# A change to a kernel

A Trainium2 kernel in Tile for eight cores. Each change is traced through the code before it is run; then its result is given, and at the end why.

## The reference

~~~python
import numpy as np
import jax
import jax.numpy as jnp
def _softmax(x, axis=-1):
    return jax.nn.softmax(x, axis=axis)
def _gelu(x):
    return jax.nn.gelu(x, approximate=True)
def _silu(x):
    return jax.nn.silu(x)
def _sigmoid(x):
    return jax.nn.sigmoid(x)
def _layernorm(x, axis=-1, eps=1e-05):
    m = jnp.mean(x, axis=axis, keepdims=True)
    v = jnp.var(x, axis=axis, keepdims=True)
    return (x - m) / jnp.sqrt(v + eps)
def _scatter_add(tgt, idx, src, axis=0):
    return tgt.at[idx].add(src)
def _segment_sum(src, seg, n):
    return jax.ops.segment_sum(src, seg, n)
kernel_name = 'mk_flamingo_gated_d1_seqx_r4_a6f72b'
def setup_float32(seed: int=0):
    np.random.seed(seed)
    _w = jnp.asarray
    def _rec_inputs():
        import jax
        import jax.numpy as jnp
        _rk = jax.random.key(0)
        x = -7.109e-05 + 0.9999 * jax.random.normal(jax.random.fold_in(_rk, 1), (4, 512, 512), jnp.float32)
        _lenS = 512 - jax.random.randint(jax.random.fold_in(_rk, 7), (4,), 0, max(1, 512 // 4) + 1, jnp.int32)
        _lenS2 = 512 - jax.random.randint(jax.random.fold_in(_rk, 8), (4,), 0, max(1, 512 // 4) + 1, jnp.int32)
        _ctx_512P = jax.random.normal(jax.random.fold_in(_rk, 11), (4, 16, 128), jnp.float32)
        _ctx_512c = jax.random.dirichlet(jax.random.fold_in(_rk, 511), 0.3 * jnp.ones((16,), jnp.float32), (4, 512))
        _ctx_512t = jnp.einsum('bsk,bkd->bsd', _ctx_512c, _ctx_512P)
        _ctx_512t = _ctx_512t * jax.lax.rsqrt(jnp.mean(jnp.square(_ctx_512t)) + 1e-12) * 0.953939
        ctx_512 = 2.81802e-05 + 1.00001 * (_ctx_512t + 0.3 * jax.random.normal(jax.random.fold_in(_rk, 611), (4, 512, 128), jnp.float32))
        _g = jax.random.normal(jax.random.fold_in(_rk, 9001), (2, 1), jnp.float32)
        _g = jnp.sign(_g) * jnp.maximum(jnp.abs(_g), 1.0) + (_g == 0) * 1.0
        g_xattn = _g[0]
        g_ffn = _g[1]
        return (x, ctx_512, g_xattn, g_ffn)
    x, ctx_512, g_xattn, g_ffn = _rec_inputs()
    def _L0_xattn_setup():
        import jax, jax.numpy as jnp
        import numpy as np
        EPS = 1e-06
        IMAGE_DIMS = 512
        key = jax.random.key(0)
        k1, k2, k3 = jax.random.split(key, 3)
        B, I, J, D = (16, 512, 512, 128)
        p = jax.random.normal(k1, (B, I, J), dtype=jnp.float32)
        k_v = jax.random.normal(k2, (B, J, D), dtype=jnp.float32)
        W_k = jax.random.normal(k3, (D, D), dtype=jnp.float32) * (1.0 / np.sqrt(D))
        b_k = jnp.zeros((D,), dtype=jnp.float32)
        ln_gamma = jnp.ones((J,), dtype=jnp.float32)
        ln_beta = jnp.zeros((J,), dtype=jnp.float32)
        return {'p': p, 'k_v': k_v, 'W_k': W_k, 'b_k': b_k, 'ln_gamma': ln_gamma, 'ln_beta': ln_beta}
    _L0_xattn_all = _L0_xattn_setup()
    _L0_xattn_in = {k: v for k, v in _L0_xattn_all.items() if k in ('W_k', 'b_k', 'ln_gamma', 'ln_beta')}
    del _L0_xattn_all
    def _L0_ffn_setup():
        import jax, jax.numpy as jnp
        import numpy as np
        B, S, H = (2, 256, 512)
        E, K, F = (8, 2, 352)
        N_SHARED = 2
        FS = F * N_SHARED
        ROUTED_SCALE = 1.0
        def _swiglu_mlp(x, wg, wu, wd):
            return jax.nn.silu(x @ wg.T) * (x @ wu.T) @ wd.T
        key = jax.random.key(0)
        ks = jax.random.split(key, 8)
        def w(k, shape, fan_in):
            return jax.random.normal(k, shape, jnp.float32) * (1.0 / np.sqrt(fan_in))
        return {'hidden_states': jax.random.normal(ks[0], (B, S, H), jnp.float32), 'gate_weight': w(ks[1], (E, H), H), 'w_gate': w(ks[2], (E, F, H), H), 'w_up': w(ks[3], (E, F, H), H), 'w_down': w(ks[4], (E, H, F), F), 'sw_gate': w(ks[5], (FS, H), H), 'sw_up': w(ks[6], (FS, H), H), 'sw_down': w(ks[7], (H, FS), FS)}
    _L0_ffn_all = _L0_ffn_setup()
    _L0_ffn_in = {k: v for k, v in _L0_ffn_all.items() if k in ('gate_weight', 'w_gate', 'w_up', 'w_down', 'sw_gate', 'sw_up', 'sw_down')}
    del _L0_ffn_all
    return {'x': x, 'ctx_512': ctx_512, 'g_xattn': g_xattn, 'g_ffn': g_ffn, 'L0_xattn_W_k': _L0_xattn_in['W_k'], 'L0_xattn_b_k': _L0_xattn_in['b_k'], 'L0_xattn_ln_gamma': _L0_xattn_in['ln_gamma'], 'L0_xattn_ln_beta': _L0_xattn_in['ln_beta'], 'L0_ffn_gate_weight': _L0_ffn_in['gate_weight'], 'L0_ffn_w_gate': _L0_ffn_in['w_gate'], 'L0_ffn_w_up': _L0_ffn_in['w_up'], 'L0_ffn_w_down': _L0_ffn_in['w_down'], 'L0_ffn_sw_gate': _L0_ffn_in['sw_gate'], 'L0_ffn_sw_up': _L0_ffn_in['sw_up'], 'L0_ffn_sw_down': _L0_ffn_in['sw_down']}
def reference_float32(x, ctx_512, g_xattn, g_ffn, L0_xattn_W_k, L0_xattn_b_k, L0_xattn_ln_gamma, L0_xattn_ln_beta, L0_ffn_gate_weight, L0_ffn_w_gate, L0_ffn_w_up, L0_ffn_w_down, L0_ffn_sw_gate, L0_ffn_sw_up, L0_ffn_sw_down):
    import jax
    import jax.numpy as jnp
    def _L0_xattn_ref(p, k_v, W_k, b_k, ln_gamma, ln_beta):
        import jax, jax.numpy as jnp
        import numpy as np
        EPS = 1e-06
        IMAGE_DIMS = 512
        kv = k_v @ W_k.T + b_k
        out = jnp.einsum('bij,bjd->bid', p, kv)
        scale = IMAGE_DIMS ** (-0.5)
        sim = jnp.einsum('bid,bjd->bij', out, kv) * scale
        mu = jnp.mean(sim, axis=-1, keepdims=True)
        var = jnp.var(sim, axis=-1, keepdims=True)
        sim = (sim - mu) * jax.lax.rsqrt(var + EPS) * ln_gamma + ln_beta
        attn = jax.nn.softmax(sim, axis=-1)
        return attn
    def _L0_ffn_ref(hidden_states, gate_weight, w_gate, w_up, w_down, sw_gate, sw_up, sw_down):
        import jax, jax.numpy as jnp
        import numpy as np
        B, S, H = (2, 256, 512)
        E, K, F = (8, 2, 352)
        N_SHARED = 2
        FS = F * N_SHARED
        ROUTED_SCALE = 1.0
        def _swiglu_mlp(x, wg, wu, wd):
            return jax.nn.silu(x @ wg.T) * (x @ wu.T) @ wd.T
        b, s, h = hidden_states.shape
        x = hidden_states.reshape(-1, h)
        T = x.shape[0]
        logits = x.astype(jnp.float32) @ gate_weight.astype(jnp.float32).T
        scores = jax.nn.softmax(logits, axis=-1)
        topk_w, topk_idx = jax.lax.top_k(scores, K)
        topk_w = topk_w / (jnp.sum(topk_w, axis=-1, keepdims=True) + 1e-20)
        topk_w = topk_w * ROUTED_SCALE
        cw = jnp.zeros((T, E), jnp.float32).at[jnp.arange(T)[:, None], topk_idx].add(topk_w)
        g = jax.nn.silu(jnp.einsum('th,efh->tef', x, w_gate)) * jnp.einsum('th,efh->tef', x, w_up)
        expert_out = jnp.einsum('tef,ehf->teh', g, w_down)
        y = jnp.einsum('te,teh->th', cw, expert_out).reshape(b, s, h)
        y = y + _swiglu_mlp(x, sw_gate, sw_up, sw_down).reshape(b, s, h)
        return y
    x = x + jnp.tanh(g_xattn[0]) * _L0_xattn_ref(_layernorm(x, axis=-1), ctx_512, L0_xattn_W_k, L0_xattn_b_k, L0_xattn_ln_gamma, L0_xattn_ln_beta)
    x = x + jnp.tanh(g_ffn[0]) * _L0_ffn_ref(_layernorm(x, axis=-1), L0_ffn_gate_weight, L0_ffn_w_gate, L0_ffn_w_up, L0_ffn_w_down, L0_ffn_sw_gate, L0_ffn_sw_up, L0_ffn_sw_down)
    return x
_drawn_inputs = setup_float32
def setup_float32(seed=0):
    import zlib
    import numpy as np
    out = dict(_drawn_inputs(seed))
    spreads = {'L0_xattn_b_k': (0.0, 2.0),
     'L0_xattn_ln_gamma': (1.0, 0.6),
     'L0_xattn_ln_beta': (0.0, 2.0)}
    factors = {'ctx_512': 3.975, 'L0_xattn_W_k': 8.0}
    for name, (base, spread) in spreads.items():
        noise = np.random.default_rng([zlib.crc32(name.encode()), seed]).standard_normal(out[name].shape)
        drawn = base * np.exp(spread * noise) if base else spread * noise
        out[name] = jnp.asarray(drawn.astype(out[name].dtype))
    for name, factor in factors.items():
        out[name] = (out[name] * factor).astype(out[name].dtype)
    return out
def setup_inputs():
    return {k: jnp.asarray(v).astype(jnp.bfloat16) for k, v in setup_float32(0).items()}
def reference(**inputs):
    out = reference_float32(**{k: v.astype(jnp.float32) for k, v in inputs.items()})
    return jax.tree.map(lambda v: v.astype(jnp.bfloat16), out)
~~~

## The kernel

This version passes the check below. Parts that the changes do not touch are left out, as marked.

~~~python
from concourse import bass, mybir
from concourse.libnrt import (
    PhysicalAddress,
    get_dma_mask_from_physical,
    logical_to_physical_core_id,
)
F32 = mybir.dt.float32
BF = mybir.dt.bfloat16
I32 = mybir.dt.int32
ALU = mybir.AluOpType
ACTF = mybir.ActivationFunctionType
AX = mybir.AxisListType
C8 = ("core_a", "core_b", "hbm")
E, CAP = 8, 128
ROUND = 128
FT = (128, 128, 96)
S512 = 512 ** -0.5
def input_shard_spec():
    return {
        "x": (("core_a", "core_b"), "hbm", None),
        "ctx_512": (("core_a", "core_b"), None, None),
        "L0_ffn_w_gate": (C8, None, None),
        "L0_ffn_w_up": (C8, None, None),
        "L0_ffn_w_down": (C8, None, None),
        "L0_ffn_sw_gate": ("hbm", ("core_a", "core_b")),
        "L0_ffn_sw_up": ("hbm", ("core_a", "core_b")),
        "L0_ffn_sw_down": (("core_a", "core_b"), "hbm"),
    }
def flat(ap):
    n = len(ap.shape) - 1
    names = " ".join("abcd"[:n])
    return ap.rearrange(f"p {names} -> p ({names})") if n > 1 else ap
def flat8(ap):
    n = len(ap.shape) - 2
    names = " ".join("abcd"[:n])
    return ap.rearrange(f"p r {names} -> p r ({names})") if n > 1 else ap
def kernel(tc, ins, outs):
    with tc.sbuf_pool(name="sb", bufs=1) as sb, tc.psum_pool(name="pm", bufs=1) as pmm, tc.manual_schedule():
        body(tc, ins, outs[0], sb, pmm)
def body(tc, ins, out, sb, pmm):
    nc = tc.nc
    V, S, G, PE, SP = nc.vector, nc.scalar, nc.gpsimd, nc.tensor, nc.sync
    def tile(shape, dt, name):
        return sb.tile(shape, dt, name=name)
    mm = [pmm.tile([128, 512], F32, name=f"mm{i}") for i in range(5)]
    tw = pmm.tile([128, 512], F32, name="tw")
    acc = [pmm.tile([128, 512], F32, name=f"acc{i}") for i in range(2)]
    turn = [0]
    def bank():
        turn[0] += 1
        return mm[turn[0] % 5]
    def bf(t):
        return t[:].bitcast(BF)
    x_sb = tile([128, 2, 512], BF, "x_sb")
# ... lines 55 to 61 left out
    sd_sb = tile([128, 352], BF, "sd_sb")
    wg_sb = tile([128, 3, 512], BF, "wg_sb")
    wu_sb = tile([128, 3, 512], BF, "wu_sb")
    wd_sb = tile([128, 4, 352], BF, "wd_sb")
# ... lines 66 to 68 left out
    SP.dma_start(out=su_sb[:], in_=ins["L0_ffn_sw_up"].rearrange("(p m) h -> p m h", m=4))
    SP.dma_start(out=gb[:, 0, :], in_=ins["L0_xattn_ln_gamma"][:].unsqueeze(0))
    SP.dma_start(out=gb[:, 1, :], in_=ins["L0_xattn_ln_beta"][:].unsqueeze(0))
    SP.dma_start(out=sd_sb[:], in_=ins["L0_ffn_sw_down"][:, :])
    for m in range(3):
        for dst, nm in ((wg_sb, "L0_ffn_w_gate"), (wu_sb, "L0_ffn_w_up")):
            SP.dma_start(out=dst[0:FT[m], m, :], in_=ins[nm][0, 128 * m:128 * m + FT[m], :])
    SP.dma_start(out=wd_sb[:], in_=ins["L0_ffn_w_down"][0].rearrange("(c p) f -> p c f", p=128))
    ident = tile([128, 128], BF, "ident")
    onesm = tile([128, 128], BF, "onesm")
# ... lines 79 to 86 left out
    iotab = tile([128, CAP], BF, "iotab")
    iotah = tile([128, 512], mybir.dt.float16, "iotah")
    gT = tile([128, 3, E * CAP], BF, "gT")
    yT = tile([128, 4, 512 + CAP], BF, "yT")
    xs = tile([128, 4, E * CAP], BF, "xs")
    mS = tile([128, 2, 352], BF, "mS")
    mSD = tile([128, 384], BF, "mSD")
    sb_su = tile([128, 3, 256], BF, "su")
    mG = [tile([128, 4, 2, fm], BF, f"mG{m}") for m, fm in enumerate(FT)]
    mD = [tile([128, 384], BF, f"mD{h}") for h in range(4)]
    aS = tile([128, 8, 2, 352], BF, "aS")
    aSD = tile([128, 8, 3, 128], BF, "aSD")
    aGt = [tile([128, 64 * fm + 128 - fm], BF, f"aG{m}") for m, fm in enumerate(FT)]
    aG = [t[:, 0:64 * fm].rearrange("p (r f) -> p r f", r=8) for t, fm in zip(aGt, FT)]
    aD = [tile([128, 8, 3, 128], BF, f"aD{h}") for h in range(4)]
    o_sb = tile([128, 4, 256], BF, "o_sb")
    o_all = tile([128, 4, 8, 256], BF, "o_all")
    V.memset(ident[:], 0.0)
    V.memset(nhalf[:], -0.5)
    V.memset(phalf[:], 0.5)
    V.memset(onesm[:], 1.0 / 512)
    V.memset(nonem[:], -1.0 / 512)
    V.memset(ones1[:], 1.0)
    V.memset(neg1[:], -1.0)
    V.memset(acc[0][96:128, 128:192], 0.0)
    V.memset(aGt[2][:, 64 * 96:], 0.0)
    for n in (3, 4, 1):
        V.memset(mm[n][:], 0.0)
    S.activation(warm[:], nhalf[:], ACTF.Exp)
    for n in (2, 0):
        S.activation(mm[n][:], nhalf[:, 0:1].to_broadcast([128, 512]), ACTF.Copy, scale=0.0)
    G.affine_select(out=ident[:], in_=ident[:], compare_op=ALU.not_equal, fill=1.0, base=0,
                    pattern=[[-1, 128]], channel_multiplier=1)
    G.dma_start(out=w_sb[:], in_=ins["L0_xattn_W_k"][:, :])
    G.dma_start(out=gx[:, 0:1], in_=ins["g_xattn"][:].unsqueeze(0).to_broadcast([128, 1]))
    G.dma_start(out=gx[:, 1:2], in_=ins["g_ffn"][:].unsqueeze(0).to_broadcast([128, 1]))
    G.dma_start(out=gw_sb[:], in_=ins["L0_ffn_gate_weight"][:, :])
    pieces = [(flat(mS[:]), flat8(aS[:]))] + [(flat(mG[m][:]), aG[m]) for m in range(3)] + \
        [(mD[h][:], flat8(aD[h][:])) for h in range(2)] + [(mSD[:], flat8(aSD[:]))] + \
        [(mD[h][:], flat8(aD[h][:])) for h in range(2, 4)]
    with tc.collective(replica_groups=[list(range(8))], shared_outs=[a for _, a in pieces] + [o_all[:]],
                       sems=len(pieces) + 6) as cc:
        def gather(n):
            m_, a_ = pieces[n]
            inc = cc.remote_dma_broadcast_einops(a_, m_, remote_sem=cc.sems[n], repeat="R p f -> S p R f")
            cc.wait_inc(cc.sems[n], inc, acquire=[a_])
        for _ in range(17):
            PE.matmul(acc[1][:, 0:128], onesm[:], ones1[:], start=True, stop=True)
        xT = tile([128, 4, 256], BF, "xT")
        p_x = [bf(bank()), bf(bank())]
        xv = x_sb[:].rearrange("p i (q m) -> p i m q", m=4)
        def x_T(u):
            for m in range(2):
                for i in range(2):
                    PE.transpose(p_x[u][:, m * 256 + i * 128:m * 256 + i * 128 + 128], xv[:, i, 2 * u + m, :], ident[:])
            (S.copy, V.tensor_copy)[u](xT[:, 2 * u:2 * u + 2, :].rearrange("p a b -> p (a b)"), p_x[u][:, 0:512])
        p_mean = bank()
        for m in range(4):
# ... lines 145 to 162 left out
        st = [tile([128, 6], F32, f"st{i}") for i in range(2)]
        mv = [tile([128, 2], F32, f"mv{i}") for i in range(2)]
        epsb = [tile([128, 1], F32, f"epsb{i}") for i in range(2)]
        m2 = [tile([128, 1], F32, f"m2{i}") for i in range(2)]
        nb = [tile([128, 1], F32, f"nb{i}") for i in range(2)]
        x_T(1)
        p_u, p_ac = mm[0], acc[0]
        PE.matmul(p_ac[:], a_sb[:], ctxcT[:], start=True, stop=True)
        acT = tile([128, 512], BF, "acT")
        V.tensor_copy(acT[:], p_ac[:])
        ngam, nbet = tile([128, 512], BF, "ngam"), mm[2]
        for m in range(4):
            PE.matmul(p_u[:, 0:256], ctxc[:, m, :], xT[:, m, :], start=(m == 0), stop=(m == 3))
        uT = tile([128, 256], BF, "uT")
        S.copy(uT[:], p_u[:, 0:256])
        p = bf(tw)
        for q, t in enumerate((sg_sb, su_sb)):
            for m in range(4):
                o = q * 352 + m * 88
                PE.transpose(p[:, o:o + 88], t[:, m, :], ident[0:88, 0:88])
        S.copy(mS[:].rearrange("c q (p m) -> c q m p", m=4), p[:, 0:704].rearrange("c (q m p) -> c q m p", q=2, m=4))
        gather(0)
        PE.matmul(mm[1][:], neg1[:], gb[:, 0, :], start=True, stop=True)
        S.copy(ngam[:], mm[1][:])
        def stats(i):
            V.bn_aggr(mv[i][:], st[i][:])
            V.tensor_scalar(epsb[i][:], mv[i][:, 1:2], 1e-5, 512e-6, ALU.add, ALU.mult)
        V.bn_stats(st[0][:], x_sb[:, 0, :])
        stats(0)
        V.bn_stats(st[1][:], x_sb[:, 1, :])
        stats(1)
        acTg = tile([128, 512], BF, "acTg")
        V.tensor_tensor(acTg[:], p_ac[:], ngam[:], ALU.mult)
        def gate_up_T(m, t):
            fm = FT[m]
            p = bf(t)
            for k in range(4):
                for q, w in enumerate((wg_sb, wu_sb)):
                    o = (k * 2 + q) * fm
                    PE.transpose(p[:, o:o + fm], w[0:fm, m, k * 128:(k + 1) * 128], ident[0:fm, 0:fm])
            return flat(mG[m][:]), p[:, 0:8 * fm]
        def down_T(src, dst, t, o):
            p = bf(t)
            for m, fm in enumerate(FT):
                PE.transpose(p[0:fm, o + m * 128:o + (m + 1) * 128], src[:, 128 * m:128 * m + fm], ident[:])
            return dst[:], p[:, o:o + 384]
        p_s = [mm[3], mm[4]]
        p_g = [mm[1], mm[0]]
        p_w = mm[3]
        turn[0] = 0
        def spin(n, t=p_w):
            for _ in range(n):
                PE.matmul(t[:], a_sb[:], acT[:], start=True, stop=True)
        def sims(t, w):
            for i in range(2):
                PE.matmul(t[i][:], uT[:, i * 128:(i + 1) * 128], w[:], start=True, stop=True)
        sims(p_s, acT)
        PE.matmul(nbet[:], neg1[:], gb[:, 1, :], start=True, stop=True)
        dG = [gate_up_T(m, (acc[1], tw)[m]) for m in range(2)]
        sims(p_g, acTg)
        dG.append(gate_up_T(2, acc[0]))
        zt = [tile([128, 512], F32, f"zt{i}") for i in range(2)]
        ssq = [tile([128, 1], F32, f"ssq{i}") for i in range(2)]
        sd = [tile([128, 1], F32, f"sd{i}") for i in range(2)]
        r = [tile([128, 1], F32, f"r{i}") for i in range(2)]
        for i in range(2):
            S.activation(xs[:, i, 0:512], p_s[i][:], ACTF.Square, scale=S512, accum_out=ssq[i][:])
        tg = tile([128, 2], F32, "tg")
        S.activation(tg[:], gx[:], ACTF.Tanh)
        tgx, tgf = tg[:, 0:1], tg[:, 1:2]
        for i in range(2):
            G.tensor_tensor(ssq[i][:], ssq[i][:], epsb[i][:], ALU.add)
            G.tensor_tensor(sd[i][:], ssq[i][:], phalf[:], ALU.pow)
            S.activation(zt[i][:], nbet[:], ACTF.Identity, scale=sd[i][:])
        V.tensor_copy(dG[0][0][:, 0:512], dG[0][1][:, 0:512])
        V.reciprocal(r[0][:], sd[0][:])
        V.tensor_copy(dG[0][0][:, 512:1024], dG[0][1][:, 512:1024])
        gather(1)
        for i in range(2):
            V.scalar_tensor_tensor(m2[i][:], tgx, 1.0 / 512, mv[i][:, 0:1], ALU.mult, ALU.add)
        for i in range(2):
            V.tensor_scalar(nb[i][:], m2[i][:], -S512, None, ALU.mult)
        G.affine_select(out=utri[:], in_=ones1[:], compare_op=ALU.is_gt, fill=0.0, base=0,
                        pattern=[[1, 128]], channel_multiplier=-1)
        G.iota(iota[:], pattern=[[1, 512]], base=0, channel_multiplier=0, allow_small_or_imprecise_dtypes=True)
        G.tensor_scalar_add(iotab[:], iota[:, 0:CAP], 1.0)
        G.tensor_copy(iotah[:], iota[:])
        ex = [tile([128, 512], F32, f"ex{i}") for i in range(2)]
# ... lines 251 to 261 left out
        def top(i):
            V.tensor_tensor_reduce(zt[i][:], p_g[i][:], zt[i][:], r[i][:], 3.0e38, ALU.add, ALU.min, nmx[i][:])
            S.activation(ex[i][:], zt[i][:], ACTF.Exp, scale=-1.0, bias=nmx[i][:], accum_out=sm[i][:])
        def ratio(i):
            V.reciprocal(rs[i][:], sm[i][:])
            V.tensor_mul(rs[i][:], rs[i][:], tgx)
        def residual(i):
            V.scalar_tensor_tensor(x2[:, i, :], ex[i][:], rs[i][:], x_sb[:, i, :], ALU.mult, ALU.add)
        def square(i):
            S.activation(xs[:, 2 + i, 0:512], x2[:, i, :], ACTF.Square, scale=S512, bias=nb[i][:], accum_out=var[i][:])
        def rstd(i):
            G.tensor_scalar(r2[i][:], var[i][:], 1e-5, None, ALU.add)
            G.tensor_tensor(r2[i][:], r2[i][:], nhalf[:], ALU.pow)
        def norm(i):
            V.tensor_scalar(xhi[:, i, :], x2[:, i, :], m2[i][:], r2[i][:], ALU.subtract, ALU.mult)
        def norm32(i):
            S.activation(ex[i][:], x2[:, i, :], ACTF.Identity, scale=r2[i][:], bias=nm[i][:])
        def shift(i):
            V.scalar_tensor_tensor(nm[i][:], m2[i][:], -1.0, r2[i][:], ALU.mult, ALU.mult)
        p_h = [bf(bank()), bf(bank())]
        def xhi_T(i):
            for k in range(4):
                PE.transpose(p_h[i][:, k * 128:(k + 1) * 128], xhi[:, i, k * 128:(k + 1) * 128], ident[:])
        def xh_evac(i):
            V.tensor_copy(xhT[:, :, i * 128:(i + 1) * 128],
                          p_h[i][:, 0:512].rearrange("p (k t) -> p k t", k=4))
        dD = [down_T(wd_sb[:, h, :], mD[h], acc[1], 384 * h) for h in range(2)]
        spin(4)
        top(0)
        V.reciprocal(r[1][:], sd[1][:])
        top(1)
        dSD = down_T(sd_sb, mSD, mm[2], 512)
        ratio(0)
        residual(0)
        square(0)
        spin(8)
        ratio(1)
        residual(1)
        square(1)
        V.tensor_copy(*dG[1])
        dD += [down_T(wd_sb[:, 2 + h, :], mD[2 + h], tw, 384 * h) for h in range(2)]
        gwT = tile([128, 4, 8], BF, "gwT")
        p_gw = bf(tw)[:, 1024 - 32:1024]
        for k in range(4):
            PE.transpose(p_gw[:, k * 8:(k + 1) * 8], gw_sb[:, k * 128:(k + 1) * 128], ident[0:8, 0:8])
        rstd(0)
        rstd(1)
        gather(2)
        shift(0)
        norm(0)
        xhi_T(0)
        norm32(0)
        S.copy(*dSD)
        xh_evac(0)
        shift(1)
        norm(1)
        norm32(1)
        S.activation(warm[:], var[1][:], ACTF.Silu)
        G.memset(gT[96:128, 2, :], 0.0)
        for h in range(4):
            G.memset(yT[:, h, :], 0.0)
        gs = tile([128, 6, 256], BF, "gs")
        aSDv = aSD[:].rearrange("p (c s) t h -> p s t c h", s=2)
        sl = [tile([128, 512], BF, f"sl{i}") for i in range(4)]
        nsl = [0]
        su = sb_su
        def silu(pg, rows):
            nsl[0] = (nsl[0] + 1) % 4
            o = sl[nsl[0]][0:rows, 0:pg.shape[1]]
            S.activation(o, pg[0:rows, :], ACTF.Silu)
            return o
        def shared(ft, i, between=None):
            n = FT[ft]
            b = bank()
            for q in range(2):
                if q and between:
                    between()
                for half in range(2):
                    o = q * 256 + half * 128
                    for k in range(4):
                        PE.matmul(b[0:n, o:o + 128], aS[:, 2 * k + half, q, ft * 128:ft * 128 + n],
                                  xhT[:, k, i * 128:(i + 1) * 128], start=(k == 0), stop=(k == 3))
            s_ = silu(b[:, 0:256], n)
            o = gs[0:n, 2 * ft:2 * ft + 2, i * 128:(i + 1) * 128]
            u = b[0:n, 256:512]
            eng = V
            if i == 1:
                S.copy(su[0:n, ft, :], u)
                u, eng = su[0:n, ft, :], G
            return lambda: eng.tensor_tensor(o, s_.rearrange("p (a b) -> p a b", a=2),
                                             u.rearrange("p (a b) -> p a b", a=2), ALU.mult)
        p_l = bf(bank())
        def xlo_T(i):
            for k in range(4):
                PE.transpose(p_l[:, i * 512 + k * 128:i * 512 + (k + 1) * 128], xlo[:, i, k * 128:(k + 1) * 128],
                             ident[:])
        def low(i):
            V.tensor_tensor(xlo[:, i, :], ex[i][:], xhi[:, i, :], ALU.subtract)
# ... lines 360 to 364 left out
        xh_evac(1)
        xlo_T(1)
        V.tensor_copy(xlT[:].rearrange("p k (i t) -> p i k t", i=2), p_l.rearrange("p (i k t) -> p i k t", i=2, k=4))
        V.tensor_copy(flat(gwT[:]), p_gw)
        mul10 = shared(1, 0)
        mul00()
        S.copy(*dG[2])
        gather(3)
        p_lg = acc[1][:, 400:416]
        for i in range(2):
            for n, src in enumerate((xhT, xlT)):
                for k in range(4):
                    PE.matmul(p_lg[:, i * 8:i * 8 + 8], src[:, k, i * 128:(i + 1) * 128], gwT[:, k, :],
                              start=(n == 0 and k == 0), stop=(n == 1 and k == 3))
        mul20 = shared(2, 0)
        lg = tile([128, 2, 8], F32, "lg")
        V.tensor_copy(flat(lg[:]), p_lg)
        m8 = tile([128, 2, 8], F32, "m8")
        i8 = tile([128, 2, 8], mybir.dt.uint32, "i8")
# ... lines 384 to 388 left out
        es = els[:, 0]
        iota8 = iota[:, 0:8].unsqueeze(1).unsqueeze(1).to_broadcast([128, 2, 2, 8])
        pick = i8[:, :, 0:2].rearrange("p i s -> p s i").unsqueeze(3).to_broadcast([128, 2, 2, 8])
        for q, op in enumerate((ALU.is_equal, ALU.is_gt)):
            V.tensor_tensor(els[:, q], iota8, pick, op)
# ... lines 394 to 397 left out
        th = tile([128, 2, 8], F32, "th")
        S.activation(flat(th[:]), flat(dd[:]), ACTF.Tanh, scale=0.5)
        mul10()
        p_pos = acc[1][:, 416:448]
        def positions():
            PE.matmul(p_pos[:, 0:8], utri[:], mx2[:, 0, 0, :], start=True, stop=True)
            PE.matmul(p_pos[:, 8:16], ones1[:], mx2[:, 0, 0, :], start=True, stop=False)
            PE.matmul(p_pos[:, 8:16], utri[:], mx2[:, 1, 0, :], start=False, stop=True)
            for i in range(2):
                PE.matmul(p_pos[:, 16:32], ones1[:], mx2[:, i].rearrange("p a b -> p (a b)"),
                          start=(i == 0), stop=(i == 1))
        mul01 = shared(0, 1, positions)
        mul11 = shared(1, 1)
        P = tile([128, 2, 8, CAP], BF, "P")
        pc = p_pos[:, 0:16].rearrange("p (i e) -> p i e", i=2)
        pmb = tile([128, 2, 8], BF, "pmb")
        V.scalar_tensor_tensor(pmb[:], pc, 1.0, mx2[:, :, 0, :], ALU.add, ALU.mult)
        pmf = tile([128, 8], F32, "pmf")
        V.scalar_tensor_tensor(pmf[:], pc[:, 1, :], 1.0, mx2[:, 1, 0, :], ALU.add, ALU.mult)
        tab = tile([1, 24], I32, "tab")
        V.tensor_scalar(tab[:, 0:8], p_pos[0:1, 16:24], 1.0, float(ROUND), ALU.max, ALU.min)
        S.copy(*dD[0])
        S.copy(*dD[1])
        for i, hf in ((0, 0), (1, 0), (0, 1)):
            if hf:
                mul20()
            V.tensor_tensor(P[:, i, 4 * hf:4 * hf + 4], iotab[:].unsqueeze(1).to_broadcast([128, 4, CAP]),
                            pmb[:, i, 4 * hf:4 * hf + 4].unsqueeze(2).to_broadcast([128, 4, CAP]), ALU.is_equal)
        for e in range(4, 8):
            G.tensor_scalar(P[:, 1, e, :], iotab[:], pmf[:, e:e + 1], None, ALU.is_equal)
        pos = tile([128, 32], F32, "pos")
        over = tile([1, 1], F32, "over")
        pv = pos[:, 0:16].rearrange("p (i e) -> p i e", i=2)
        el = tile([128, 2, 8], F32, "el")
        hm = tile([128, 2, 8], F32, "hm")
        gather(4)
        gather(5)
        mul01()
        mul11()
# ... lines 437 to 463 left out
        def gate_up(m, hf, by_pool=False):
            fm = FT[m]
            pg, pu = bank(), bank()
            for q, dst in enumerate((pg, pu)):
                for ee in range(4):
                    e = 4 * hf + ee
                    for k in range(4):
                        w0 = ((e * 4 + k) * 2 + q) * fm
                        PE.matmul(dst[:, ee * CAP:(ee + 1) * CAP].shape_from_register(srs[e]),
                                  aGt[m][:, w0:w0 + 128],
                                  xs[:, k, e * CAP:(e + 1) * CAP].shape_from_register(srs[e]),
                                  start=(k == 0), stop=(k == 3), skip_group_check=True)
            s_ = silu(pg, fm)
            o = gT[0:fm, m, hf * 512:(hf + 1) * 512]
            if by_pool:
                u = sb_su[0:fm, 0:2, :].rearrange("p a b -> p (a b)")
                S.copy(u, pu[0:fm, :])
                G.tensor_tensor(o, s_[0:fm, :], u, ALU.mult)
            else:
                V.tensor_tensor(o, s_[0:fm, :], pu[0:fm, :], ALU.mult)
        Wm = tile([128, 2, 512], BF, "Wm")
        wab = [zt[i // 2][:].bitcast(BF)[:, 512 * (i % 2):512 * (i % 2) + 512] for i in range(4)]
        def weigh(i):
            for s in range(2):
                V.tensor_scalar(wab[2 * i + s], iotah[:], gp[:, s, i:i + 1], wm[:, s, i:i + 1],
                                        ALU.is_equal, ALU.mult)
        def weigh_add(i):
            G.tensor_add(Wm[:, i, :], wab[2 * i], wab[2 * i + 1])
        pm2 = tile([128, 2, 8], BF, "pm2")
        wt = tile([128, 2, 2, 8], F32, "wt")
        def second_round(ba, bb):
            bas = xlT[:, :, 0:128]
            gas = xlT[:, 0:3, 128:256]
            P2 = P[:, :, 0, :]
            V.tensor_scalar_add(pm2[:], pmb[:], -float(ROUND))
            V.tensor_tensor(wt[:].rearrange("p s i e -> p (s i) e"), es[:].rearrange("p s i e -> p (s i) e"),
                            wv[:].rearrange("p s i -> p (s i)").unsqueeze(2).to_broadcast([128, 4, 8]), ALU.mult)
            V.tensor_tensor(wt[:, 0], wt[:, 0], wt[:, 1], ALU.add)
            with tc.For_i(0, 8, 1) as e:
                V.tensor_tensor(P2, iotab[:].unsqueeze(1).to_broadcast([128, 2, CAP]),
                                pm2[:, :, bass.ds(e, 1)].to_broadcast([128, 2, CAP]), ALU.is_equal)
                for k in range(4):
                    for i in range(2):
                        PE.matmul(ba[:, k * CAP:(k + 1) * CAP], xhi[:, i, k * 128:(k + 1) * 128], P2[:, i, :],
                                  start=(i == 0), stop=(i == 1), skip_group_check=True)
                V.tensor_copy(bas, ba[:].rearrange("p (k n) -> p k n", k=4))
                for m, fm in enumerate(FT):
                    for q, t in enumerate((ba, bb)):
                        for k in range(4):
                            PE.matmul(t[0:fm, m * CAP:(m + 1) * CAP],
                                      aGt[m][:, bass.ds(e * (8 * fm) + (k * 2 + q) * fm, fm)], bas[:, k, :],
                                      start=(k == 0), stop=(k == 3), skip_group_check=True)
                for r, c0, c1 in ((128, 0, 2), (96, 2, 3)):
                    S.activation(sl[0][0:r, c0 * CAP:c1 * CAP], ba[0:r, c0 * CAP:c1 * CAP], ACTF.Silu)
                    V.tensor_tensor(gas[0:r, c0:c1, :],
                                    sl[0][0:r, c0 * CAP:c1 * CAP].rearrange("p (m n) -> p m n", n=CAP),
                                    bb[0:r, c0 * CAP:c1 * CAP].rearrange("p (m n) -> p m n", n=CAP), ALU.mult)
                for h in range(4):
                    for m, fm in enumerate(FT):
                        PE.matmul(ba[:, h * 128:(h + 1) * 128], gas[0:fm, m, :],
                                  aD[h][0:fm, bass.ds(e, 1), m, :], start=(m == 0), stop=(m == 2),
                                  skip_group_check=True)
                V.tensor_copy(xlo[:, 0, :], ba[:])
                V.tensor_tensor(P2, P2, wt[:, 0, :, bass.ds(e, 1)].to_broadcast([128, 2, CAP]), ALU.mult)
                for i in range(2):
                    PE.transpose(bf(bb)[:, i * 128:(i + 1) * 128], P2[:, i, :], ident[:])
                V.tensor_copy(xlo[:, 1, 0:256], bf(bb)[:, 0:256])
                for i, t in enumerate((ba, bb)):
                    PE.matmul(t[:], xlo[:, 1, i * 128:(i + 1) * 128], xlo[:, 0, :], start=True, stop=True)
                    V.scalar_tensor_tensor(x2[:, i, :], t[:], tgf, x2[:, i, :], ALU.mult, ALU.add)
        y = tile([128, 4, 512], BF, "y")
        WT = tile([128, 4, 256], BF, "WT")
        def down(h, hf):
            p_y = bank()
            for ee in range(4):
                e = 4 * hf + ee
                for m in range(3):
                    PE.matmul(p_y[:, ee * CAP:(ee + 1) * CAP].shape_from_register(srs[e]),
                              aD[h][:, e, m, :],
                              gT[:, m, e * CAP:(e + 1) * CAP].shape_from_register(srs[e]),
                              start=(m == 0), stop=(m == 2), skip_group_check=True)
            return p_y
        def pack(h, hf, p_y, ees=range(4)):
            for ee in ees:
                e = 4 * hf + ee
                (V.tensor_copy, S.copy)[h % 2](yT[:, h, bass.ds(offs[h % 2][e], CAP)],
                                               p_y[:, ee * CAP:(ee + 1) * CAP])
        def unpack(h):
            p = bf(tw if h == 2 else bank())[:, 0:512]
            for s in range(4):
                PE.transpose(p[:, s * 128:(s + 1) * 128], yT[:, h, s * 128:(s + 1) * 128], ident[:])
            (V.tensor_copy, S.copy, S.copy, V.tensor_copy)[h](y[:, :, h * 128:(h + 1) * 128], p.rearrange("p (s t) -> p s t", s=4))
        def combine(h, rows=(0, 1)):
            for i in rows:
                for s in range(4):
                    PE.matmul(acc[i][:, h * 128:(h + 1) * 128], WT[:, s, i * 128:(i + 1) * 128],
                              y[:, s, h * 128:(h + 1) * 128], start=False, stop=(s == 3), skip_group_check=True)
        def finish(c, rows=(0, 1)):
            for i in rows:
                V.scalar_tensor_tensor(o_sb[:, 2 * c + i, :], acc[i][:, c * 256:(c + 1) * 256], tgf,
                                       x2[:, i, c * 256:(c + 1) * 256], ALU.mult, ALU.add)
        def shared_down(c, rows=(0, 1)):
            for i in rows:
                for t in range(6):
                    n = FT[t // 2]
                    PE.matmul(acc[i][:, c * 256:(c + 1) * 256], gs[0:n, t, i * 128:(i + 1) * 128],
                              aSDv[0:n, t % 2, t // 2, 2 * c:2 * c + 2], start=(t == 0 and c == 0), stop=False,
                              skip_group_check=True)
        z8 = tile([128, 2], F32, "z8")
        den = tile([128, 2], F32, "den")
        wv = tile([128, 2, 2], F32, "wv")
        t1 = tile([128, 2, 2, 8], F32, "t1")
        t2 = tile([128, 2, 2, 8], F32, "t2")
# ... lines 577 to 581 left out
        V.tensor_mul(el[:], el[:], hm[:])
        V.tensor_tensor(t1[:, 0], es[:, 0], pv, ALU.mult)
        V.tensor_reduce(z8[:], el[:], AX.X, ALU.add)
        V.tensor_tensor(t1[:, 1], es[:, 1], pv, ALU.mult)
        V.scalar_tensor_tensor(den[:], z8[:], 1e-20, el[:, :, 1], ALU.mult, ALU.add)
        V.tensor_tensor(t2[:].rearrange("p a b e -> p (a b) e"), es[:].rearrange("p a b e -> p (a b) e"),
                        pos[:, 24:32].unsqueeze(1).to_broadcast([128, 4, 8]), ALU.mult)
        gate_up(1, 0, True)
        S.copy(*dD[2])
        S.copy(*dD[3])
        gather(7)
        V.tensor_scalar_add(den[:], den[:], 1.0)
        V.tensor_reduce(lp[:], t1[:], AX.X, ALU.add)
        V.reciprocal(wv[:, 0, :], den[:])
        V.tensor_reduce(op[:], t2[:], AX.X, ALU.add)
        V.tensor_mul(wv[:, 1, :], wv[:, 0, :], el[:, :, 1])
        V.tensor_add(gp[:], lp[:], op[:])
        V.scalar_tensor_tensor(wm[:], lp[:], float(ROUND), wv[:], ALU.is_lt, ALU.mult)
        weigh(0)
        gate_up(0, 1)
        weigh(1)
        weigh_add(0)
        gate_up(1, 1, True)
        weigh_add(1)
        gather(8)
        _, flag = nc.values_load_multi_w_load_instructions(
            tab[0:1, 16:17], min_val=0, max_val=1, skip_runtime_bounds_check_because="the result of a comparison")
        offs = []
        for eng in (mybir.EngineType.DVE, mybir.EngineType.Activation):
            _, o = nc.values_load_multi_w_load_instructions(
                tab[0:1, 8:16], engines=[eng], min_val=0, max_val=512,
                skip_runtime_bounds_check_because="prefix sums of at most 512 assignments")
            offs.append(o)
        gate_up(2, 0)
        gate_up(2, 1)
        p00 = down(0, 0)
        p10 = down(1, 0)
        p01 = down(0, 1)
        p11 = down(1, 1)
        p_wt = bf(tw)
        for s in range(4):
            for i in range(2):
                PE.transpose(p_wt[:, s * 256 + i * 128:s * 256 + (i + 1) * 128], Wm[:, i, s * 128:(s + 1) * 128],
                             ident[:])
        pack(0, 0, p00)
        pack(1, 0, p10)
        pack(0, 1, p01)
        pack(1, 1, p11)
        V.tensor_copy(flat(WT[:]), p_wt)
        with tc.If(flag[0] != 0, preferred_fallthrough_block=False):
            second_round(mm[(turn[0] + 4) % 5], tw)
        shared_down(0, (0,))
        unpack(0)
        shared_down(0, (1,))
        unpack(1)
        combine(0)
        p20 = down(2, 0)
        pack(2, 0, p20, (0,))
        combine(1)
        finish(0)
        pack(2, 0, p20, (1, 2, 3))
        p21 = down(2, 1)
        p30 = down(3, 0)
        p31 = down(3, 1)
        pack(3, 0, p30)
        pack(2, 1, p21)
        pack(3, 1, p31)
        shared_down(1)
        unpack(2)
        unpack(3)
        for i in range(2):
            combine(2, (i,))
            combine(3, (i,))
        finish(1)
# ... lines 656 to 658 left out
        for arm in tc.SwitchCoreId([mybir.EngineType.Pool, mybir.EngineType.SP]):
# ... lines 660 to 664 left out
            for j, (n, r) in enumerate(parts):
                s = cc.sems[len(pieces) + j]
                if me:
                    cc.remote_dma(o_all[r, n, me], o_sb[r, n], remote_sem=s, pid=to.pnc, routing_id=to.rid,
                                  dma_engine_mask=get_dma_mask_from_physical(here, phys[0]))
                else:
                    if j % 2 == 0 and n != 3:
                        for i in range(2):
# ... lines 673 to 678 left out
~~~

## The check

Each version is built for the chip and then run in the instruction-level simulator with its race detector on. The run must end, and the outputs must be finite and agree with the reference within bounds. A version can fail by a data race, a semaphore race, a deadlock, NaN or inf, wrong values, a read of memory that it has not written, or a refusal by the build. The simulator fills memory that was never written with NaN and refuses most reads of bytes that still belong to an earlier tile. Tile gives a tile its slot at its first write; tiles of one tag take their slots in the order in which the code first writes them, while other ready work may be reordered; a deadlock over slots is found when the kernel is built.

## Change 1, to the kernel above

~~~diff
--- before.py
+++ after.py
@@ -90,15 +90,17 @@
     yT = tile([128, 4, 512 + CAP], BF, "yT")
     xs = tile([128, 4, E * CAP], BF, "xs")
     mS = tile([128, 2, 352], BF, "mS")
-    mSD = tile([128, 384], BF, "mSD")
+    mSD = tile([128, 2, 128], BF, "mSD")
+    mT = tile([96, 5, 128], BF, "mT")
     sb_su = tile([128, 3, 256], BF, "su")
     mG = [tile([128, 4, 2, fm], BF, f"mG{m}") for m, fm in enumerate(FT)]
-    mD = [tile([128, 384], BF, f"mD{h}") for h in range(4)]
+    mD = tile([128, 4, 2, 128], BF, "mD")
     aS = tile([128, 8, 2, 352], BF, "aS")
-    aSD = tile([128, 8, 3, 128], BF, "aSD")
+    aSD = tile([128, 8, 2, 128], BF, "aSD")
+    aT = tile([128, 8, 5, 128], BF, "aT")
     aGt = [tile([128, 64 * fm + 128 - fm], BF, f"aG{m}") for m, fm in enumerate(FT)]
     aG = [t[:, 0:64 * fm].rearrange("p (r f) -> p r f", r=8) for t, fm in zip(aGt, FT)]
-    aD = [tile([128, 8, 3, 128], BF, f"aD{h}") for h in range(4)]
+    aD = [tile([128, 8, 2, 128], BF, f"aD{h}") for h in range(4)]
     o_sb = tile([128, 4, 256], BF, "o_sb")
     o_all = tile([128, 4, 8, 256], BF, "o_all")
     V.memset(ident[:], 0.0)
@@ -121,9 +123,10 @@
     G.dma_start(out=gx[:, 0:1], in_=ins["g_xattn"][:].unsqueeze(0).to_broadcast([128, 1]))
     G.dma_start(out=gx[:, 1:2], in_=ins["g_ffn"][:].unsqueeze(0).to_broadcast([128, 1]))
     G.dma_start(out=gw_sb[:], in_=ins["L0_ffn_gate_weight"][:, :])
+    G.memset(aT[96:128].rearrange("p r t h -> p (r t h)").bitcast(F32), 0.0)
     pieces = [(flat(mS[:]), flat8(aS[:]))] + [(flat(mG[m][:]), aG[m]) for m in range(3)] + \
-        [(mD[h][:], flat8(aD[h][:])) for h in range(2)] + [(mSD[:], flat8(aSD[:]))] + \
-        [(mD[h][:], flat8(aD[h][:])) for h in range(2, 4)]
+        [(flat(mT[:]), flat8(aT[0:96]))] + [(flat(mD[:, h]), flat8(aD[h][:])) for h in range(2)] + \
+        [(flat(mSD[:]), flat8(aSD[:]))] + [(flat(mD[:, h]), flat8(aD[h][:])) for h in range(2, 4)]
     with tc.collective(replica_groups=[list(range(8))], shared_outs=[a for _, a in pieces] + [o_all[:]],
                        sems=len(pieces) + 6) as cc:
         def gather(n):
@@ -183,7 +186,6 @@
         S.copy(mS[:].rearrange("c q (p m) -> c q m p", m=4), p[:, 0:704].rearrange("c (q m p) -> c q m p", q=2, m=4))
         gather(0)
         PE.matmul(mm[1][:], neg1[:], gb[:, 0, :], start=True, stop=True)
-        S.copy(ngam[:], mm[1][:])
         def stats(i):
             V.bn_aggr(mv[i][:], st[i][:])
             V.tensor_scalar(epsb[i][:], mv[i][:, 1:2], 1e-5, 512e-6, ALU.add, ALU.mult)
@@ -191,8 +193,6 @@
         stats(0)
         V.bn_stats(st[1][:], x_sb[:, 1, :])
         stats(1)
-        acTg = tile([128, 512], BF, "acTg")
-        V.tensor_tensor(acTg[:], p_ac[:], ngam[:], ALU.mult)
         def gate_up_T(m, t):
             fm = FT[m]
             p = bf(t)
@@ -201,11 +201,14 @@
                     o = (k * 2 + q) * fm
                     PE.transpose(p[:, o:o + fm], w[0:fm, m, k * 128:(k + 1) * 128], ident[0:fm, 0:fm])
             return flat(mG[m][:]), p[:, 0:8 * fm]
-        def down_T(src, dst, t, o):
+        def down_T(src, t, o):
             p = bf(t)
             for m, fm in enumerate(FT):
                 PE.transpose(p[0:fm, o + m * 128:o + (m + 1) * 128], src[:, 128 * m:128 * m + fm], ident[:])
-            return dst[:], p[:, o:o + 384]
+        def down_evac(t, o, n, two, three):
+            v = bf(t)[:, o:o + 384 * n].rearrange("p (n m c) -> p n m c", n=n, m=3)
+            S.copy(two, v[:, :, 0:2, :])
+            S.copy(three, v[0:96, :, 2, :])
         p_s = [mm[3], mm[4]]
         p_g = [mm[1], mm[0]]
         p_w = mm[3]
@@ -217,16 +220,21 @@
             for i in range(2):
                 PE.matmul(t[i][:], uT[:, i * 128:(i + 1) * 128], w[:], start=True, stop=True)
         sims(p_s, acT)
+        ssq = [tile([128, 1], F32, f"ssq{i}") for i in range(2)]
+        def sumsq(i):
+            S.activation(xs[:, i, 0:512], p_s[i][:], ACTF.Square, scale=S512, accum_out=ssq[i][:])
+        sumsq(0)
+        S.copy(ngam[:], mm[1][:])
+        sumsq(1)
+        acTg = tile([128, 512], BF, "acTg")
+        V.tensor_tensor(acTg[:], p_ac[:], ngam[:], ALU.mult)
         PE.matmul(nbet[:], neg1[:], gb[:, 1, :], start=True, stop=True)
         dG = [gate_up_T(m, (acc[1], tw)[m]) for m in range(2)]
         sims(p_g, acTg)
         dG.append(gate_up_T(2, acc[0]))
         zt = [tile([128, 512], F32, f"zt{i}") for i in range(2)]
-        ssq = [tile([128, 1], F32, f"ssq{i}") for i in range(2)]
         sd = [tile([128, 1], F32, f"sd{i}") for i in range(2)]
         r = [tile([128, 1], F32, f"r{i}") for i in range(2)]
-        for i in range(2):
-            S.activation(xs[:, i, 0:512], p_s[i][:], ACTF.Square, scale=S512, accum_out=ssq[i][:])
         tg = tile([128, 2], F32, "tg")
         S.activation(tg[:], gx[:], ACTF.Tanh)
         tgx, tgf = tg[:, 0:1], tg[:, 1:2]
@@ -236,12 +244,9 @@
             S.activation(zt[i][:], nbet[:], ACTF.Identity, scale=sd[i][:])
         V.tensor_copy(dG[0][0][:, 0:512], dG[0][1][:, 0:512])
         V.reciprocal(r[0][:], sd[0][:])
-        V.tensor_copy(dG[0][0][:, 512:1024], dG[0][1][:, 512:1024])
-        gather(1)
         for i in range(2):
-            V.scalar_tensor_tensor(m2[i][:], tgx, 1.0 / 512, mv[i][:, 0:1], ALU.mult, ALU.add)
-        for i in range(2):
-            V.tensor_scalar(nb[i][:], m2[i][:], -S512, None, ALU.mult)
+            G.tensor_scalar(m2[i][:], tgx, 1.0 / 512, mv[i][:, 0:1], ALU.mult, ALU.add)
+            G.tensor_scalar(nb[i][:], m2[i][:], -S512, None, ALU.mult)
         G.affine_select(out=utri[:], in_=ones1[:], compare_op=ALU.is_gt, fill=0.0, base=0,
                         pattern=[[1, 128]], channel_multiplier=-1)
         G.iota(iota[:], pattern=[[1, 512]], base=0, channel_multiplier=0, allow_small_or_imprecise_dtypes=True)
@@ -285,12 +290,15 @@
         def xh_evac(i):
             V.tensor_copy(xhT[:, :, i * 128:(i + 1) * 128],
                           p_h[i][:, 0:512].rearrange("p (k t) -> p k t", k=4))
-        dD = [down_T(wd_sb[:, h, :], mD[h], acc[1], 384 * h) for h in range(2)]
         spin(4)
         top(0)
         V.reciprocal(r[1][:], sd[1][:])
+        V.tensor_copy(dG[0][0][:, 512:1024], dG[0][1][:, 512:1024])
+        gather(1)
+        for h in range(2):
+            down_T(wd_sb[:, h, :], acc[1], 384 * h)
         top(1)
-        dSD = down_T(sd_sb, mSD, mm[2], 512)
+        down_T(sd_sb, mm[2], 512)
         ratio(0)
         residual(0)
         square(0)
@@ -299,7 +307,8 @@
         residual(1)
         square(1)
         V.tensor_copy(*dG[1])
-        dD += [down_T(wd_sb[:, 2 + h, :], mD[2 + h], tw, 384 * h) for h in range(2)]
+        for h in range(2):
+            down_T(wd_sb[:, 2 + h, :], tw, 384 * h)
         gwT = tile([128, 4, 8], BF, "gwT")
         p_gw = bf(tw)[:, 1024 - 32:1024]
         for k in range(4):
@@ -311,7 +320,7 @@
         norm(0)
         xhi_T(0)
         norm32(0)
-        S.copy(*dSD)
+        down_evac(mm[2], 512, 1, mSD[:].unsqueeze(1), mT[:, 4:5, :])
         xh_evac(0)
         shift(1)
         norm(1)
@@ -322,6 +331,7 @@
             G.memset(yT[:, h, :], 0.0)
         gs = tile([128, 6, 256], BF, "gs")
         aSDv = aSD[:].rearrange("p (c s) t h -> p s t c h", s=2)
+        aTv = aT[:, :, 4, :].rearrange("p (c s) h -> p s c h", s=2)
         sl = [tile([128, 512], BF, f"sl{i}") for i in range(4)]
         nsl = [0]
         su = sb_su
@@ -368,6 +378,7 @@
         V.tensor_copy(flat(gwT[:]), p_gw)
         mul10 = shared(1, 0)
         mul00()
+        down_evac(tw, 0, 2, mD[:, 2:4], mT[:, 2:4, :])
         S.copy(*dG[2])
         gather(3)
         p_lg = acc[1][:, 400:416]
@@ -416,8 +427,7 @@
         V.scalar_tensor_tensor(pmf[:], pc[:, 1, :], 1.0, mx2[:, 1, 0, :], ALU.add, ALU.mult)
         tab = tile([1, 24], I32, "tab")
         V.tensor_scalar(tab[:, 0:8], p_pos[0:1, 16:24], 1.0, float(ROUND), ALU.max, ALU.min)
-        S.copy(*dD[0])
-        S.copy(*dD[1])
+        down_evac(acc[1], 0, 2, mD[:, 0:2], mT[:, 0:2, :])
         for i, hf in ((0, 0), (1, 0), (0, 1)):
             if hf:
                 mul20()
@@ -521,7 +531,8 @@
                 for h in range(4):
                     for m, fm in enumerate(FT):
                         PE.matmul(ba[:, h * 128:(h + 1) * 128], gas[0:fm, m, :],
-                                  aD[h][0:fm, bass.ds(e, 1), m, :], start=(m == 0), stop=(m == 2),
+                                  aT[0:fm, bass.ds(e, 1), h, :] if m == 2 else aD[h][0:fm, bass.ds(e, 1), m, :],
+                                  start=(m == 0), stop=(m == 2),
                                   skip_group_check=True)
                 V.tensor_copy(xlo[:, 0, :], ba[:])
                 V.tensor_tensor(P2, P2, wt[:, 0, :, bass.ds(e, 1)].to_broadcast([128, 2, CAP]), ALU.mult)
@@ -539,7 +550,7 @@
                 e = 4 * hf + ee
                 for m in range(3):
                     PE.matmul(p_y[:, ee * CAP:(ee + 1) * CAP].shape_from_register(srs[e]),
-                              aD[h][:, e, m, :],
+                              aT[:, e, h, :] if m == 2 else aD[h][:, e, m, :],
                               gT[:, m, e * CAP:(e + 1) * CAP].shape_from_register(srs[e]),
                               start=(m == 0), stop=(m == 2), skip_group_check=True)
             return p_y
@@ -562,11 +573,12 @@
             for i in rows:
                 V.scalar_tensor_tensor(o_sb[:, 2 * c + i, :], acc[i][:, c * 256:(c + 1) * 256], tgf,
                                        x2[:, i, c * 256:(c + 1) * 256], ALU.mult, ALU.add)
-        def shared_down(c, rows=(0, 1)):
+        def shared_down(c, rows=(0, 1), ts=range(6)):
             for i in rows:
-                for t in range(6):
+                for t in ts:
                     n = FT[t // 2]
                     PE.matmul(acc[i][:, c * 256:(c + 1) * 256], gs[0:n, t, i * 128:(i + 1) * 128],
+                              aTv[0:n, t % 2, 2 * c:2 * c + 2] if t > 3 else
                               aSDv[0:n, t % 2, t // 2, 2 * c:2 * c + 2], start=(t == 0 and c == 0), stop=False,
                               skip_group_check=True)
         z8 = tile([128, 2], F32, "z8")
@@ -587,8 +599,6 @@
         V.tensor_tensor(t2[:].rearrange("p a b e -> p (a b) e"), es[:].rearrange("p a b e -> p (a b) e"),
                         pos[:, 24:32].unsqueeze(1).to_broadcast([128, 4, 8]), ALU.mult)
         gate_up(1, 0, True)
-        S.copy(*dD[2])
-        S.copy(*dD[3])
         gather(7)
         V.tensor_scalar_add(den[:], den[:], 1.0)
         V.tensor_reduce(lp[:], t1[:], AX.X, ALU.add)
@@ -604,6 +614,7 @@
         gate_up(1, 1, True)
         weigh_add(1)
         gather(8)
+        gather(9)
         _, flag = nc.values_load_multi_w_load_instructions(
             tab[0:1, 16:17], min_val=0, max_val=1, skip_runtime_bounds_check_because="the result of a comparison")
         offs = []
@@ -632,21 +643,22 @@
             second_round(mm[(turn[0] + 4) % 5], tw)
         shared_down(0, (0,))
         unpack(0)
+        unpack(1)
         shared_down(0, (1,))
-        unpack(1)
         combine(0)
-        p20 = down(2, 0)
-        pack(2, 0, p20, (0,))
         combine(1)
         finish(0)
-        pack(2, 0, p20, (1, 2, 3))
+        p20 = down(2, 0)
         p21 = down(2, 1)
+        pack(2, 0, p20)
+        shared_down(1, (0,), range(3))
         p30 = down(3, 0)
         p31 = down(3, 1)
         pack(3, 0, p30)
         pack(2, 1, p21)
         pack(3, 1, p31)
-        shared_down(1)
+        shared_down(1, (0,), range(3, 6))
+        shared_down(1, (1,))
         unpack(2)
         unpack(3)
         for i in range(2):
~~~

### Trace

1. The hunks in order.
 - Tiles: `mSD` becomes [128,2,128]; `mT` [96,5,128] is new; the four `mD` tiles become one [128,4,2,128]; `aSD` and `aD[h]` lose their third block; `aT` [128,8,5,128] is new.
 - `G.memset(aT[96:128]...)` is added; `pieces` grows from 9 to 10, with `mT`/`aT[0:96]` at index 4.
 - The `ngam` copy, `acTg` and the sums of squares move to just after `sims(p_s, acT)`.
 - `down_T` loses its destination; `down_evac` copies two full blocks and one 96-row block.
 - `m2` and `nb` move from Vector to Pool.
 - The second half of `dG[0]`'s copy and `gather(1)` move after `top(0)`; the first two `down_T` follow them.
 - The three evacuations (`mm[2]`, `tw`, `acc[1]`) use `down_evac`; `aTv` is added.
 - `second_round`, `down` and `shared_down` read `aT` for block 2.
 - `gather(9)` is added; the tail order of unpack, down, pack and shared_down changes.

2. Space, in bytes per partition. Old: mSD 768, mD 4·768 = 3072, aSD 6144, aD 4·6144 = 24576, sum 34560. New: mSD 512, mT 1280, mD 2048, aSD 4096, aT 10240, aD 4·4096 = 16384, sum 34560. There is no growth.

3. Do the piece shapes pair up? `flat(mT[:])` is [96,640]; `flat8(aT[0:96])` takes [96,8,5,128] to [96,8,640]. `flat(mD[:, h])` is [128,256] against `flat8(aD[h][:])` [128,8,256]; `mSD` and `aSD` likewise. The source has 96 partitions, a size the Trainium skill's DMA page says spreads over 16 engines. How the broadcast helper computes `inc` is not printed, but the value is passed straight to `wait_inc`, so no constant in the kernel disagrees with it.

4. Which numbers are gathered, and when? The printed calls are 0 to 5, then 7, 8, 9. Index 6 was needed before as well and is not printed, so it lies in the lines left out at 437 to 463. New meaning: 4 = mT, 5 = mD0, 6 = mD1, 7 = mSD, 8 = mD2, 9 = mD3. `mT[:, 4:5]` is written from `mm[2]` before `xh_evac(0)`, `mT[:, 2:4]` from `tw` after `mul00()`, and `mT[:, 0:2]` together with `mD[:, 0:2]` from `acc[1]` just before the `P` tiles. `gather(4)` stands after all three. `mD[:, 2:4]` is written in the same call as `mT[:, 2:4]`, well before `gather(8)`. No source is rewritten after its gather. The final semaphores use `cc.sems[len(pieces) + j]`, and `sems=len(pieces) + 6` grows with them to 16, so no index collides.

5. `down_evac` shapes. For `n=2`: `bf(t)[:, 0:768]` viewed as [128,2,3,128]; `v[:, :, 0:2, :]` is [128,2,2,128], matching `mD[:, 2:4]`; `v[0:96, :, 2, :]` is [96,2,128], matching `mT[:, 2:4, :]`. For `n=1`, columns 512 to 895: [128,1,2,128] against `mSD[:].unsqueeze(1)`, and [96,1,128] against `mT[:, 4:5, :]`. `down_T` writes rows 0 to 95 of block 2 and all rows of blocks 0 and 1, so every element read was written. The old copy's 32 extra rows are no longer read at all. ScalarE may read bf16 from PSUM.

6. Are PSUM banks overwritten too early? `acc[1]` holds `dG[0]`, 1024 bf16 columns. Its second half now stays until after `V.reciprocal(r[1]...)`; the `down_T` pair into `acc[1]` is written after that copy, and `spin(4)` writes only `mm[3]`. Had `down_T` stayed where it was, it would have destroyed columns 512 to 767; it moved along. `p_lg` and `p_pos` occupy fp32 columns 400 to 447, beyond the evacuated 0 to 383. In `tw`, `V.tensor_copy(*dG[1])` comes before `down_T` into 0 to 767, and `p_gw` uses 992 to 1023. In `mm[2]`, `p_h[1]` uses bf16 columns 0 to 511 and the shared-down block uses 512 to 895. Transposes and single groups there do not lean on each other's accumulate bits. Vector and Scalar touching one bank are put in order by Tile's bank tracking within one tensor.

7. The moved `ngam`. `mm[1]` receives the gamma matmul; between it and `S.copy(ngam[:], mm[1][:])` PE writes `mm[3]` and `mm[4]` only. `sims(p_g, acTg)` overwrites `mm[1]` later and itself needs `acTg`, which needs `ngam`. `acTg` reads `acc[0]` before `gate_up_T(2, acc[0])` replaces it. `sumsq` reads `p_s` right after its producer, and `spin(4)` into `mm[3]` is later. The order holds.

8. `m2` on Pool: (tgx · 1/512) + mean, the same formula as the Vector form. All operands are SBUF [128,1]; a pointer scalar on Pool `tensor_scalar` appears already in the `P` line with `pmf`. `nb` reads `m2` on the same partitions, hence the same Q7 core, so the skill's warning about partitions that a different core wrote does not reach it. `square`, `norm` and `shift` read these later on other engines under Tile's own dependencies.

9. Rows 96 to 127 of `aT`: does `down` read bytes nobody wrote? It takes `aT[:, e, h, :]` with all 128 rows against `gT[:, 2, ...]`. Rows 0 to 95 come from the broadcast into `aT[0:96]`, acquired by `gather(4)`. Rows 96 to 127 come from the Pool memset: 8·5·128 = 5120 bf16, 2560 fp32 words, the whole row. The two partition ranges are disjoint, so remote writes do not meet the memset. The product there is 0·0, since `G.memset(gT[96:128, 2, :], 0.0)` remains. In `second_round`, `aT[0:96, ds(e,1), h, :]` replaces an operand of the same [fm,1,128] shape.

10. `shared_down`: t = 4 and 5 give `aTv[0:96, t % 2, 2c:2c+2]`, the slice [96,2,128] of block 4, which holds the shared weights; t = 0 to 3 stay in `aSDv` with t // 2 at most 1. The rank split (c s) is the same in both views. `gather(7)` and `gather(4)` precede.

11. Tail. For c = 0, each `acc[i]` gets one `start=True` at t = 0, which clears the bank's bits; columns 256 to 511 are then first touched by `shared_down(1)` with t = 0 and overwritten there. For row 0, t = 0..2 run first and 3..5 later, with no start in between; `combine(2)` and `combine(3)` follow. `finish(0)` reads columns 0 to 255 after both combines.

12. Bank turns with T at `p11`: unpack(0) T+1, unpack(1) T+2 (p00's), p20 T+3 (p10's), p21 T+4 (p01's), p30 T+5 (p11's), p31 T+6 (unpack(0)'s), unpack(3) T+7 (unpack(1)'s). Each earlier holder is read in program order before its reuse. `pack(2,0)` precedes `pack(2,1)` on Vector and `pack(3,0)` precedes `pack(3,1)` on Scalar, so overlapping dynamic columns of `yT` keep expert order. `unpack(2)` uses `tw`, already emptied into `WT`.

13. Weighing. No stale name remains: `dD` and `dSD` are gone from every printed use. The riskiest new access is the 128-row read of `aT` in `down`, closed by the memset of rows 96 to 127 together with `gather(4)` on rows 0 to 95. What stays open is only how the broadcast helper treats a 96-partition part of a tile, which is not printed. The forecast is a pass.

Verdict before the run: it passes the check (chance of passing: 83 in 100).

### Result

The version passed the check.

## Why change 1 passed

A near version gave wrong values:

~~~text
AssertionError: relative error 2.071843e-01 > 2e-2
assert 0.2071843011998617 < 0.02
~~~

From that version to this one:

~~~diff
--- before.py
+++ after.py
@@ -291,6 +291,4 @@
             V.tensor_copy(xhT[:, :, i * 128:(i + 1) * 128],
                           p_h[i][:, 0:512].rearrange("p (k t) -> p k t", k=4))
-        for h in range(2):
-            down_T(wd_sb[:, h, :], acc[1], 384 * h)
         spin(4)
         top(0)
@@ -298,4 +296,6 @@
         V.tensor_copy(dG[0][0][:, 512:1024], dG[0][1][:, 512:1024])
         gather(1)
+        for h in range(2):
+            down_T(wd_sb[:, h, :], acc[1], 384 * h)
         top(1)
         down_T(sd_sb, mm[2], 512)
~~~

The place that the near version breaks is bank `acc[1]`. `dG[0]` transposes the first expert piece into all 1024 bf16 columns of it, and change 1 delays the copy of columns 512 to 1023 until after `top(0)`. The line `V.tensor_copy(dG[0][0][:, 512:1024], dG[0][1][:, 512:1024])` must therefore come before anything else writes that half. The two calls `down_T(wd_sb[:, h, :], acc[1], 384 * h)` write columns 0 to 767.

In the passing version they follow the copy and `gather(1)`, so Tile makes the transposes wait for the read. In the near version they precede it in program order. Dependencies follow that order, so the late copy is ordered after the transposes and takes 512 to 767 from `wd_sb` data (640 to 767 in rows 0 to 95 only, since the third block is 96 rows high). Those 256 columns land in `mG[0]`, `gather(1)` broadcasts them, and, since each core sends its own expert, every core multiplies with wrong gate/up weights for all eight experts. All values are finite and every access is ordered, so no race or NaN is reported, only `relative error 2.071843e-01 > 2e-2`.

The message names no buffer, but the version differs only in these lines. The deciding rule comes from the code: the columns of a PSUM bank must be read before they are overwritten, and Tile orders accesses as written. In the kernel before change 1 both halves were copied before `down_T` was called.

On a chip. No chip run of this version is shown, and a pass in the simulator leaves that open.

The trace in hindsight. The forecast was right. Step 6 decided it: it names columns 512 to 767 as what `down_T` would have destroyed and the copy that now precedes it, which is what the near version shows. The result settles the doubt of step 13 for the simulator: the broadcast accepts the 96-partition part `aT[0:96]`. Step 4 rested on left-out lines for `gather(6)`; steps 3 and 13 left the helper's handling open.

To carry over. When a PSUM evacuation is moved later in a Tile kernel, check each writer of that bank between the old and new places column by column: dependency tracking keeps the written order, so an overwrite before the copy gives wrong values without a race.
